# A change to a kernel

A Trainium2 kernel in raw Bass. Each change is traced through the code before it is run; then its result is given, and at the end why.

## The inputs

From the reference program:

~~~python
kernel_name = 'mk_macaron_d2_jaxref_r8_441be5'
~~~

The reference program's inputs, by name, type and shape:

~~~text
L0_attn_x: float32 [8, 512, 128]
L0_attn_qkv_weight: float32 [384, 128]
L0_attn_qkv_weight_mask: float32 [384, 128]
L0_attn_out_weight: float32 [128, 128]
L0_attn_out_weight_mask: float32 [128, 128]
L0_attn_out_bias: float32 [128]
L0_attn_out_bias_mask: float32 [128]
L0_ffn_W_base: float32 [128, 128]
L0_ffn_b_base: float32 [128]
L0_ffn_Wd1: float32 [8, 128, 32]
L0_ffn_bd1: float32 [8, 32]
L0_ffn_Wd2: float32 [8, 32, 128]
L0_ffn_bd2: float32 [8, 128]
L0_ffn_Wa_down: float32 [8, 128, 64]
L0_ffn_ba_down: float32 [8, 64]
L0_ffn_Wa_up: float32 [8, 64, 128]
L0_ffn_ba_up: float32 [8, 128]
L1_attn_conv_kernel: float32 [3, 1, 128]
L1_attn_A_log: float32 [128, 16]
L1_attn_W_bc: float32 [128, 32]
L1_attn_b_bc: float32 [32]
L1_attn_Dcoeff: float32 [128]
L1_attn_W_dt: float32 [128, 64]
L1_attn_b_dt: float32 [64]
L1_attn_W_dtp: float32 [64, 128]
L1_attn_b_dtp: float32 [128]
L1_ffn_gate_w: float32 [128, 8]
L1_ffn_bias: float32 [8]
L1_ffn_up_w: float32 [8, 128, 512]
L1_ffn_up_b: float32 [8, 512]
L1_ffn_down_w: float32 [8, 512, 128]
L1_ffn_down_b: float32 [8, 128]
L1_ffn_sw_up: float32 [128, 512]
L1_ffn_sb_up: float32 [512]
L1_ffn_sw_down: float32 [512, 128]
L1_ffn_sb_down: float32 [128]
~~~

## The kernel

This version passes the check below. Parts that the changes do not touch are left out, as marked.

~~~python
from collections import namedtuple
from contextlib import ExitStack
import concourse.bass as bass
from concourse import mybir
ALU = mybir.AluOpType
ACT = mybir.ActivationFunctionType
AX = mybir.AxisListType
F32 = mybir.dt.float32
BF16 = mybir.dt.bfloat16
P = 128
NB, L, D = 8, 512, 128
NC = L // P
EPS = 1e-5
def record(**named):
    return namedtuple("Record", named)(**named)
def over_sequences(eng, step):
    step(0, None, 0)
    with eng.Fori(0, NB // 2 - 1) as i:
        step(2 * i + 1, 2 * i, 1)
        step(2 * i + 2, 2 * i + 1, 0)
    step(NB - 1, NB - 2, 1)
    step(None, NB - 1, 0)
class Chain:
    def __init__(self, eng, sem, per):
        self.eng, self.sem, self.per = eng, sem, per
# ... lines 26 to 33 left out
def set_up(block, g, ins, sem):
# ... lines 35 to 37 left out
    def _(sp):
        for b in range(NB):
            sp.dma_start(g.X[:, b], ins["L0_attn_x"][b].rearrange("(c p) d -> p c d", p=P)).then_inc(x_in[b], 16)
    @block.gpsimd
    def _(pool):
        pool.memset(g.identf[:, :], 0.0).then_inc(made, 1)
        pool.memset(g.onesf[:, :], 1.0)
        pool.memset(g.neghalf[:, :, :], -0.5).then_inc(made, 1)
        pool.wait_ge(made, 2)
        pool.affine_select(out=g.identf[:, :], in_=g.identf[:, :], compare_op=ALU.not_equal, fill=1.0,
                           base=0, pattern=[[-1, P]], channel_multiplier=1).then_inc(made, 1)
        pool.wait_ge(made, 3)
        pool.tensor_copy(g.identb[:, :], g.identf[:, :])
    @block.vector
    def _(dve):
        for b in range(NB):
            take_stats(dve, g, b, x_in[b], 16)
def take_stats(dve, g, b, x_done, n):
    dve.wait_ge(x_done, n)
    dve.tensor_scalar(g.carrier[:, b, :], g.X[:, b, 0, 0:1], 1.0, None, ALU.mult)
    for c in range(NC):
        last = dve.bn_stats(g.bn6[:, b, c, :], g.X[:, b, c, :])
    return last
def take_variance(dve, g, step, seqs=slice(0, NB), at=0):
    even, odd = (lambda k: g.bn6[:, seqs, :, k]), (lambda k: g.bn6[:, seqs, :, 3 + k])
    t, u, mean = g.ln_t[:, seqs, :], g.ln_u[:, seqs, :], g.mean[:, seqs, :]
    dve.tensor_tensor(mean, even(1), odd(1), ALU.add)
    dve.tensor_tensor(t, even(1), odd(1), ALU.subtract)
    dve.tensor_tensor(u, even(2), odd(2), ALU.add).then_inc(step, 1)
    dve.wait_ge(step, at + 1)
    dve.scalar_tensor_tensor(out=t, in0=t, scalar=0.25, in1=t, op0=ALU.mult, op1=ALU.mult)
    dve.tensor_scalar(u, u, 1.0 / D, EPS, ALU.mult, ALU.add)
    dve.tensor_scalar(mean, mean, 0.5, None, ALU.mult).then_inc(step, 1)
    dve.wait_ge(step, at + 2)
    dve.tensor_tensor(u, u, t, ALU.add).then_inc(step, 1)
def take_rstd(pool, g, step, ready, others=None):
    pool.wait_ge(step, 3)
    pool.tensor_tensor(g.rstd[:, 0, :], g.ln_u[:, 0, :], g.neghalf[:, 0, :], ALU.pow).then_inc(ready, 1)
# ... lines 76 to 81 stand in the diff
        last = dve.tensor_scalar(out[:, c, :], g.X[:, b, c, :], g.mean[:, b, c:c + 1], g.rstd[:, b, c:c + 1],
                                 ALU.subtract, ALU.mult)
    return last
E0, H0, R0 = 8, 32, 64
HALF = E0 // 2
# ... lines 87 to 92 stand in the diff
    mk = sem("aw_masks")
    tr = sem("aw_transposed")
# ... lines 95 to 106 left out
    pT = ctx.enter_context(nc.psum_tensor("aw_pT", [P, 2, 512], F32))
# ... lines 108 to 110 left out
    def _(sp):
        sp.dma_start(w2[:, :, :], ins["L0_ffn_Wd2"].rearrange("(g e) h d -> (e h) g d", g=2)).then_inc(ld, 16)
        sp.dma_start(w.wd1[:, :, :], ins["L0_ffn_Wd1"].rearrange("e d h -> d e h")).then_inc(ld, 16)
        sp.dma_start(w.sel[:, :, 0:R0], ins["L0_ffn_Wa_down"].rearrange("e d r -> d e r")).then_inc(ld, 16)
        sp.dma_start(w.wbase[:, :], ins["L0_ffn_W_base"]).then_inc(ld, 16)
# ... lines 116 to 149 left out
    def _(pe):
        pe.wait_ge(g.consts_made, 3)
        pe.wait_ge(ld, 64)
        for half in range(2):
            last = pe.transpose(pT[:, half, 0:P], w2[:, half, :], g.identf[:, :])
        last.then_inc(tr, 1)
        pe.wait_ge(cp, 1)
        pe.wait_ge(ld2, 128)
        for half in range(2):
            pe.matmul(pW[:, half, 0:P], w2T[:, half, :], w2T[:, half, :], start=True, stop=True)
            last = pe.matmul(pB[:, half, 0:E0], w2T[:, half, :], w.b2T[:, :], start=True, stop=True)
        last.then_inc(mm, 1)
    @block.vector
    def _(dve):
# ... lines 164 to 168 left out
        dve.tensor_tensor(bd1_rest[:, :], bd1[0:64, :], w.bd1_parts[0:64, :], ALU.subtract).then_inc(bp, 1)
# ... lines 170 to 176 left out
        dve.tensor_copy(w2T[:, :, :], pT[:, :, 0:P]).then_inc(cp, 1)
# ... lines 178 to 184 left out
        for half in range(2):
            h_cols = slice(0, P) if half == 0 else slice(D + 1, LOSSCOL)
            one = P + D if half == 0 else D
            dve.tensor_tensor(w.loss[:, half, h_cols], pW[:, half, 0:P],
                              block_mask[:, :, :].rearrange("p e h -> p (e h)"), ALU.mult)
# ... lines 190 to 196 stand in the diff
        "adapter_ready", "a_done", "a_ready", "y_done", "y_free", "pick", "score")})
    with ExitStack() as ctx:
        def sb(name, shape):
            return ctx.enter_context(nc.sbuf_tensor(f"{tag}_{name}", shape, F32))
        def ps(name, shape):
            return ctx.enter_context(nc.psum_tensor(f"{tag}_{name}", shape, F32))
        hx = [sb(f"hx{i}", [P, NC, 2 * P + D + 1]) for i in range(2)]
        xT = [sb(f"xT{i}", [P, L]) for i in range(2)]
# ... lines 205 to 208 left out
        score = sb("score", [P, E0])
        small = sb("small", [P, 4, E0])
# ... lines 211 to 217 stand in the diff
        one_col = slice(P + D, P + D + 1)
# ... lines 219 to 234 stand in the diff
                for i in range(2):
                    pool.memset(hx[i][:, :, one_col], 1.0)
# ... lines 237 to 242 stand in the diff
            def transpose(b, par):
                pe.wait_ge(s.xn_ready, b + 1)
# ... lines 245 to 250 stand in the diff
                    for c in range(NC):
                        pe.matmul(pH[c // 2][:, c % 2, :], w.ones3[:, :], w.bd1_parts[:, :], start=True, stop=False)
                        last = pe.matmul(pH[c // 2][:, c % 2, :], xT[par][:, c * P:(c + 1) * P],
                                         w.wd1[:, :, :].rearrange("d e h -> d (e h)"), start=False, stop=True)
                        if c % 2:
# ... lines 256 to 261 stand in the diff
                            pe.matmul(pG[half][:, 0:LOSSCOL], hx[par][:, c, h_cols[half]],
                                      hx[par][:, c, gram_cols[half]], start=(c == 0), stop=(c == NC - 1))
                if old is not None:
                    pe.wait_ge(s.adapter_ready, old + 1)
                    pe.matmul(pA[0:R0, :], picked[1 - par][:, 0:R0], xT[1 - par][:, :],
                              start=True, stop=True).then_inc(s.a_done, 1)
                if new is not None:
                    for c in range(NC):
# ... lines 270 to 275 stand in the diff
                    for c in range(NC):
                        pe.matmul(pY[:, c, :], xT[1 - par][:, c * P:(c + 1) * P], w.wbase[:, :],
                                  start=True, stop=False)
                        last = pe.matmul(pY[:, c, :], aT[1 - par][:, c * P:(c + 1) * P],
                                         picked[1 - par][0:R0 + 1, R0:R0 + D], start=False, stop=True)
                    last.then_inc(s.y_done, 1)
                if new is not None:
                    pe.wait_ge(s.score_ready, new + 1)
# ... lines 284 to 290 stand in the diff
                act.wait_ge(s.xT_done, b + 1)
                act.copy(xT[par][:, :], pT[:, :, :].rearrange("p c t -> p (c t)")).then_inc(s.xT_ready, 1)
            def step(new, old, par):
                if new is not None:
                    for q in range(2):
                        act.wait_ge(s.h_done, 2 * new + q + 1)
                        for half in range(2):
# ... lines 298 to 303 stand in the diff
                                   bias=picked[1 - par][0:R0, R0 + D:WSEL]).then_inc(s.a_ready, 1)
                if has_next(new, 1):
# ... lines 306 to 313 stand in the diff
            pick_chain = Chain(dve, s.pick, 3 + E0 - 1)
            def norm(b, par):
                normalise(dve, g, b, hx[par][:, :, x_cols], s.rstd).then_inc(s.xn_ready, 1)
            def step(new, old, par):
                if new is not None:
# ... lines 319 to 329 left out
                    dve.scalar_tensor_tensor(out=score[:, :], in0=w.expert_mask[:, 1, :], scalar=part[:, 1:2],
                                             in1=score[:, :], op0=ALU.mult, op1=ALU.add).then_inc(s.score_ready, 1)
# ... lines 332 to 344 left out
                    for e in range(E0):
# ... lines 346 to 350 left out
                        if e < E0 - 1:
# ... lines 352 to 354 left out
                if old is not None:
                    dve.wait_ge(s.y_done, old + 1)
# ... lines 357 to 369 stand in the diff
SCALE = float(D) ** -0.5
# ... lines 371 to 375 left out
def attention_weights(block, ctx, nc, g, w, ins, sem):
# ... lines 377 to 380 left out
    def sb(name, shape):
        return ctx.enter_context(nc.sbuf_tensor(name, shape, F32))
    wt, mask, masked = sb("tw_w", [P, 4, D]), sb("tw_m", [P, 4, D]), sb("tw_masked_w", [P, 4, D])
    bias, bias_mask = sb("tw_b", [P, D]), sb("tw_bm", [P, D])
    pT = ctx.enter_context(nc.psum_tensor("tw_pT", [P, 4, P], F32))
    @block.sync
    def _(sp):
        for dst, qkv, out in ((wt, "L0_attn_qkv_weight", "L0_attn_out_weight"),
                              (mask, "L0_attn_qkv_weight_mask", "L0_attn_out_weight_mask")):
            sp.dma_start(dst[:, 0:3, :], ins[qkv].rearrange("(j o) k -> o j k", o=P)).then_inc(ld, 16)
            sp.dma_start(dst[:, 3, :], ins[out]).then_inc(ld, 16)
        sp.dma_start(bias[:, :], ins["L0_attn_out_bias"].rearrange("(a o) -> a o", a=1).broadcast_to([P, D])
                     ).then_inc(ld, 16)
        sp.dma_start(bias_mask[:, :], ins["L0_attn_out_bias_mask"].rearrange("(a o) -> a o", a=1).broadcast_to([P, D])
                     ).then_inc(ld, 16)
    @block.vector
    def _(dve):
        dve.wait_ge(ld, 96)
        dve.scalar_tensor_tensor(out=masked[:, :, :], in0=mask[:, :, :], scalar=0.0, in1=wt[:, :, :],
                                 op0=ALU.is_gt, op1=ALU.mult).then_inc(mk, 1)
        dve.scalar_tensor_tensor(out=w.bo[:, :], in0=bias_mask[:, :], scalar=0.0, in1=bias[:, :],
                                 op0=ALU.is_gt, op1=ALU.mult)
        dve.wait_ge(tr, 1)
        dve.tensor_copy(w.wT[:, :, :], pT[:, :, :]).then_inc(cp, 1)
    @block.tensor
    def _(pe):
        pe.wait_ge(mk, 1)
        for j in range(4):
            last = pe.transpose(pT[:, j, :], masked[:, j, :], g.identf[:, :])
        last.then_inc(tr, 1)
# ... lines 411 to 421 left out
    after = nxt + 1 if follows(nxt) else None
# ... lines 423 to 426 left out
        use = 0
    elif prev is None:
        number, use = len(Z_HEAD), len(Z_HEAD)
    else:
        number = seq * len(Z_PLAN) + (len(Z_HEAD) - missing["prev"] - (missing["after"] if nxt is None else 0))
        use = len(Z_HEAD)
# ... lines 433 to 445 left out
def attention(nc, g, w, sem):
# ... lines 447 to 455 left out
    with ExitStack() as ctx:
        def sb(name, shape, dt=F32):
            return ctx.enter_context(nc.sbuf_tensor(f"at_{name}", shape, dt))
        def ps(name, shape):
            return ctx.enter_context(nc.psum_tensor(f"at_{name}", shape, F32))
        xn = sb("xn", [P, NC, D])
        xT = sb("xT", [P, L])
# ... lines 463 to 481 left out
        block = ctx.enter_context(nc.Block())
        def rows(h, n):
# ... lines 484 to 813 left out
        def _(dve):
# ... lines 815 to 841 left out
            def norm(seq):
                if not isinstance(seq, int) or seq > 0:
                    dve.wait_ge(s.xT_ready, seq)
                normalise(dve, g, seq, xn[:, :, :], s.rstd).then_inc(s.xn_ready, 1)
# ... lines 846 to 869 left out
E1, I1 = 8, 4 * D
NI = I1 // P
NT = NB * NC
# ... lines 873 to 876 left out
def moe_tiles(nc, ctx, sem, tag):
    def sb(name, shape):
        return ctx.enter_context(nc.sbuf_tensor(f"{tag}_{name}", shape, F32))
    s = record(**{n: sem(f"{tag}_{n}") for n in (
        "var", "rstd", "w_in", "xn_ready", "xT_done", "xT_ready", "xT_stored", "logit_done", "logit_ready", "sig", "step",
        "counted", "shared_bias", "acc_done", "listed", "list_ready", "up_done", "gelu_done",
        "down_done", "shared_acc", "norm_step", "x_done", "x_out", "fin", "stats", "product", "shifted", "logit_taken")})
    return record(
        s=s, load_in=[sem(f"{tag}_load{i}") for i in range(2)],
# ... lines 886 to 892 stand in the diff
    s, into = m.s, m.load_in[0]
    sp.dma_start(m.gate[:, :], ins["L1_ffn_gate_w"]).then_inc(s.w_in, 16)
    sp.dma_start(m.gate_b[:, :], ins["L1_ffn_bias"].rearrange("(a e) -> a e", a=1).broadcast_to([P, E1])
                 ).then_inc(s.w_in, 16)
    sp.dma_start(m.up[0][:, :], ins["L1_ffn_sw_up"]).then_inc(into, 16)
    sp.dma_start(m.down[0][:, :, :], ins["L1_ffn_sw_down"].rearrange("(k i) h -> i k h", i=P)).then_inc(into, 16)
# ... lines 899 to 905 stand in the diff
    pD_free = [sem(f"{tag}_pD_free{i}") for i in range(2)]
    with ExitStack() as ctx:
        def sb(name, shape, dt=F32, to=ctx):
            return to.enter_context(nc.sbuf_tensor(f"{tag}_{name}", shape, dt))
        def ps(name, shape, to):
            return to.enter_context(nc.psum_tensor(f"{tag}_{name}", shape, F32))
        acc = sb("acc", [P, NT, D])
        w8 = sb("w8", [P, NT, E1])
# ... lines 914 to 982 stand in the diff
            sig = sb("sig", [P, NT, E1], to=c2)
            z2 = sb("z2", [P, NT, E1], to=c2)
            eq = sb("eq", [P, NT, E1], to=c2)
            hot = [sb(f"hot{i}", [P, NT, E1], to=c2) for i in range(2)]
            top = sb("top", [P, NT], to=c2)
            den = sb("den", [P, NT], to=c2)
# ... lines 989 to 1006 left out
            def listed_experts(eng, expert):
                eng.wait_ge(s.list_ready, 1)
# ... lines 1009 to 1015 left out
            def _(sp):
                def expert(n, buf, place, trip, is_last):
# ... lines 1018 to 1022 left out
                    sp.dma_start(up_b[buf][:, :], ins["L1_ffn_up_b"][e].rearrange("(k i) -> i k", i=P),
                                 allow_slow_non_contiguous=True).then_inc(load_in[buf], 16)
# ... lines 1025 to 1031 stand in the diff
                        sp.dma_start(out[b].rearrange("(c p) d -> p c d", p=P), g.X[:, b]).then_inc(s.x_out, 16)
                    sp.wait_ge(s.x_out, 16 * NB)
            @block.gpsimd
            def _(pool):
# ... lines 1036 to 1043 left out
                if ahead is not None:
                    make_scan_constants(pool, g, ahead)
                if lead is not None:
                    zero_columns(pool, lead)
                    take_shift(pool, g, lead, slice(0, 1), 0)
                    take_shift(pool, g, lead, slice(1, 2), 1)
                    for n in range(NS):
# ... lines 1051 to 1058 stand in the diff
                        act.wait_ge(s.up_done, NI * (NB * n + t) + k + 1)
                        act.activation(hidden[t % 2][:, k, :], pU[k][:, :], ACT.Gelu, bias=up_b[buf][:, k:k + 1]
                                       ).then_inc(s.gelu_done, 1)
                for t in range(NB + 1):
                    if t < NB:
                        gelus(0, 0, t)
                    if t > 0:
                        act.wait_ge(s.down_done, t)
                        act.copy(acc[:, (t - 1) * NC:t * NC, :], pD[(t - 1) % 2][:, :, :]).then_inc(s.shared_acc, 1)
                def expert(n, buf, place, trip, is_last):
# ... lines 1069 to 1083 stand in the diff
                def wide(tile):
                    return tile[:, :].unsqueeze(2).broadcast_to([P, NT, E1])
                def per_expert(row):
                    return row[:, :].unsqueeze(1).broadcast_to([P, NT, E1])
                dve.wait_ge(s.fin, 3)
                for i, z in enumerate((logit, z2)):
# ... lines 1090 to 1131 left out
                for b in range(NB):
                    tiles = slice(b * NC, (b + 1) * NC)
# ... lines 1134 to 1141 left out
                def finish(b):
                    tiles = slice(b * NC, (b + 1) * NC)
# ... lines 1144 to 1184 left out
            def _(pe):
# ... lines 1186 to 1210 left out
                def expert(n, buf, place, trip, is_last):
                    pe.wait_ge(load_in[buf], LOADS * (trip + 2 - buf))
                    for t in range(NB + 1):
                        if t < NB:
                            up_product(n, buf, t)
# ... lines 1216 to 1222 stand in the diff
                listed_experts(pe, expert)
NS = 16
RT = 64
DG = P // NS
ROUNDS = 4
TILES = 4
# ... lines 1229 to 1236 left out
def scan_weights(sb, sem):
    return record(
# ... lines 1239 to 1244 left out
        total=sb("ss_total", [P, (2 * ROUNDS - 1) * DG]), loaded=sem("ss_w_in"), made=sem("ss_made"))
SCAN_LOADS = 9
def load_scan_weights(sp, q, ins):
# ... lines 1248 to 1260 left out
def make_scan_constants(pool, g, q):
    pool.memset(q.spread32[:, :, :, :], 0.0).then_inc(q.made, 1)
    pool.memset(q.pick_bc[:, :, :, :], 0.0).then_inc(q.made, 1)
    pool.memset(q.total[:, :], 1.0).then_inc(q.made, 1)
# ... lines 1265 to 1279 left out
    first = (ROUNDS - 1) * DG
    columns = q.total.shape[1]
    pool.affine_select(out=q.total[:, :], in_=q.total[:, :], compare_op=ALU.is_ge, fill=0.0,
                       base=NS * first, pattern=[[-NS, columns]], channel_multiplier=1).then_inc(q.made, 1)
    made += 1
    pool.wait_ge(q.made, made)
    pool.affine_select(out=q.total[:, :], in_=q.total[:, :], compare_op=ALU.is_ge, fill=0.0,
                       base=NS - 1 - NS * first, pattern=[[NS, columns]], channel_multiplier=-1).then_inc(q.made, 1)
    pool.wait_ge(q.loaded, SCAN_LOADS * 16)
    for k in range(3):
        pool.tensor_scalar(q.diag_k[:, k, :], g.identf[:, :], q.kT[:, k:k + 1], None, ALU.mult)
    pool.tensor_scalar(q.diag_d[:, :], g.identf[:, :], q.dcoef[:, :], None, ALU.mult).then_inc(q.made, 1)
# ... lines 1292 to 1299 stand in the diff
        dt=sb("dt", [P, L]), xdt=sb("xdt", [P, L]), rest=sb("rest", [P, L]), parts=sb("parts", [P, PARTS, L], BF16),
        stack=[sb(f"stack{i}", [PARTS * 32, TILES, L], BF16) for i in range(2)],
# ... lines 1302 to 1308 stand in the diff
            "stats", "var", "rstd", "product", "shifted", "xn_ready", "xT_done", "xT_ready", "u_done", "e_ready",
# ... lines 1310 to 1315 stand in the diff
    last.then_inc(s.zeros_made, 1)
def take_shift(pool, g, s, seqs, n):
    pool.wait_ge(s.var, 3 * min(n, 2) + 3)
    pool.tensor_tensor(g.rstd[:, seqs, :], g.ln_u[:, seqs, :], g.neghalf[:, seqs, :], ALU.pow).then_inc(s.rstd, 1)
    pool.wait_ge(s.rstd, n + 1)
    pool.tensor_tensor(s.shift[:, seqs, :], g.mean[:, seqs, :], g.rstd[:, seqs, :], ALU.mult).then_inc(s.product, 1)
    pool.wait_ge(s.product, n + 1)
    pool.tensor_scalar(s.shift[:, seqs, :], s.shift[:, seqs, :], -1.0, None, ALU.mult).then_inc(s.shifted, 1)
# ... lines 1324 to 1333 left out
def inputs_pool(pool, s, b, n):
    if n == 1:
        pool.wait_ge(s.wm_ready, b + 1)
        pool.tensor_tensor(s.nd[:, :], s.wm[:, :], s.edt[:, :], ALU.add).then_inc(s.nd_ready, 1)
# ... lines 1338 to 1341 left out
    if n == 3:
# ... lines 1343 to 1345 left out
        pool.tensor_tensor(s.dt[:, :], s.lnw[:, :], s.corr[:, :], ALU.add).then_inc(s.dt_ready, 1)
    if n == 4:
        pool.wait_ge(s.dt_ready, b + 1)
        pool.tensor_tensor(s.xdt[:, :], s.xT[b % X_SEQS][:, 1:L + 1], s.dt[:, :], ALU.mult).then_inc(s.xdt_ready, 1)
    if n == 6:
        pool.wait_ge(s.high, b + 1)
        pool.tensor_tensor(s.rest[:, :], s.xdt[:, :], s.parts[:, 0, :], ALU.subtract).then_inc(s.rested, 1)
    if n == 8:
        pool.wait_ge(s.mid, b + 1)
        pool.tensor_tensor(s.parts[:, 2, :], s.rest[:, :], s.parts[:, 1, :], ALU.subtract).then_inc(s.split, 1)
# ... lines 1356 to 1360 left out
        ins = pe.transpose(s.zx[:, c * P:(c + 1) * P], s.xn[:, c, :], g.identf[:, :])
# ... lines 1362 to 1365 left out
    ins = pe.matmul(s.zx[:, :], q.diag_k[:, k, :], s.xT[b % X_SEQS][:, k:k + L], start=(k == 0), stop=(k == 2))
# ... lines 1367 to 1390 left out
def scan_norm(act, g, s, b, half):
# ... lines 1392 to 1395 left out
    for c in (2 * half, 2 * half + 1):
        last = act.activation(s.xn[:, c, :], g.X[:, b, c, :], ACT.Identity, bias=s.shift[:, b, c:c + 1],
                              scale=g.rstd[:, b, c:c + 1])
    if half:
        last.then_inc(s.xn_ready, 1)
def front(act, q, s, b, n):
    if n == 2:
# ... lines 1403 to 1406 left out
        act.copy(s.xT[b % X_SEQS][:, 1:L + 1], s.zx[:, :]).then_inc(s.xT_ready, 1)
    if n == 6:
        act.wait_ge(s.u_done, b + 1)
        act.activation(s.e[:, :], s.zx[:, :], ACT.Exp, scale=-1.0).then_inc(s.e_ready, 1)
    if n == 7:
        act.wait_ge(s.e_ready, b + 1)
        act.activation(s.e1[:, :], s.e[:, :], ACT.Ln, bias=1.0).then_inc(s.e1_ready, 1)
    if n == 8:
# ... lines 1415 to 1417 left out
        act.activation(s.inv[:, :], s.e1[:, :], ACT.Exp, scale=-1.0).then_inc(s.inv_ready, 1)
    if n == 12:
        act.wait_ge(s.bc_done, b + 1)
        act.activation(s.dt1[LOW:P, :], s.zy[LOW:P, :], ACT.Identity, bias=q.b_dt[LOW:P, :])
        act.activation(s.bc[:, :], s.zy[0:2 * NS, :], ACT.Identity, bias=q.b_bc[:, :]).then_inc(s.bc_ready, 1)
    if n == 14:
# ... lines 1424 to 1426 left out
        act.activation(s.edt[:, :], s.zy[:, :], ACT.Exp, bias=q.b_dtp[:, :]).then_inc(s.e_dt, 1)
    if n == 15:
        act.wait_ge(s.e_dt, b + 1)
        act.activation(s.w1[:, :], s.edt[:, :], ACT.Identity, bias=1.0).then_inc(s.w_ready, 1)
def back(act, s, b, n):
    if n == 0:
        act.wait_ge(s.w_ready, b + 1)
        act.activation(s.wm[:, :], s.w1[:, :], ACT.Identity, scale=-1.0, bias=1.0).then_inc(s.wm_ready, 1)
# ... lines 1435 to 1437 left out
    if n == 1:
        act.wait_ge(s.ln_ready, b + 1)
        act.activation(s.rw[:, :], s.lnw[:, :], ACT.Exp, scale=-1.0).then_inc(s.r_ready, 1)
    if n == 5:
# ... lines 1442 to 1444 left out
        act.copy(s.parts[:, 0, :], s.xdt[:, :]).then_inc(s.high, 1)
# ... lines 1446 to 1456 stand in the diff
        pe.wait_ge(s.zeros_made, 1)
        for k in range(3):
            convolve(pe, q, s, 0, k)
    if t == 6:
        project(pe, q, s, 0)
        transpose_x(pe, g, s, 1)
    if t == 7:
# ... lines 1464 to 1470 stand in the diff
    if t == 4:
# ... lines 1472 to 1492 left out
def selective_scan(nc, g, q, lead, m2, ins, sem, tag):
    s, r = lead, m2.s
    y = record(**{n: sem(f"{tag}_{n}") for n in ("a_made", "alpha", "beta", "h", "hc", "y_taken", "y_done")})
    dt_in = [sem(f"{tag}_dt_in{i}") for i in range(DT_RING)]
    with ExitStack() as ctx:
        def sb(name, shape, dt=F32):
            return ctx.enter_context(nc.sbuf_tensor(f"{tag}_{name}", shape, dt))
        def ps(name, shape):
            return ctx.enter_context(nc.psum_tensor(f"{tag}_{name}", shape, F32))
# ... lines 1502 to 1509 left out
        rows = sb("rows", [P, NC, D])
# ... lines 1511 to 1515 left out
        def over_steps(step):
            for b in range(NB + 2):
                step(b if b < NB else None, b - 1 if 0 < b <= NB else None, b - 2 if b > 1 else None)
# ... lines 1519 to 1536 left out
        block = ctx.enter_context(nc.Block())
        @block.sync
        def _(sp):
            load_shared(sp, m2, ins)
            def load_dt(b, n):
# ... lines 1542 to 1545 left out
                first = channels(n)
# ... lines 1547 to 1549 left out
            def step(new, old, older):
                for n in range(NS):
                    if n + DT_RING < NS:
                        if old is not None:
                            load_dt(old, n + DT_RING)
                    elif new is not None:
                        load_dt(new, n + DT_RING - NS)
                    if new and n == 4:
                        write_dt(sp, s, new)
                    if new and n in (7, 9, 11):
                        stack_part(sp, s, new, (n - 7) // 2)
# ... lines 1561 to 1594 left out
        def _(pe):
# ... lines 1596 to 1608 left out
            def skip_term(b):
                if b > 0:
                    pe.wait_ge(y.y_taken, b)
                for t in range(TILES):
                    rows = slice(32 * t, 32 * t + 32)
                    pe.matmul(pY[rows, :], q.diag_d[:, rows], s.xT[b % X_SEQS][:, 1:L + 1], start=True, stop=False,
                              skip_group_check=True)
            def add_group(b, n):
                wait_for(pe, y.hc, NS * b + n)
                tile = n % TILES
                first = (ROUNDS - 1 - n // TILES) * DG
                pe.matmul(pY[32 * tile:32 * tile + 32, :], q.total[:, first:first + 32], hc[(NS * b + n) % HC_RING][:, :],
                          start=False, stop=(n // TILES == ROUNDS - 1), skip_group_check=True).then_inc(s.summed, 1)
            def transpose_rows(b):
                pe.wait_ge(r.xn_ready, b + 1)
                pe.wait_ge(s.us_ready, min(b + 6, NB))
                if b > 0:
                    pe.wait_ge(r.logit_taken, b)
                for c in range(NC):
                    ins = pe.transpose(s.zx[:, c * P:(c + 1) * P], rows[:, c, :], g.identf[:, :])
                ins.then_inc(r.xT_done, 1)
            def row_logits(b):
                pe.wait_ge(r.w_in, 32)
                pe.wait_ge(r.xT_ready, b + 1)
                for c in range(NC):
                    ins = pe.matmul(s.zx[:, c * E1:(c + 1) * E1], m2.xT_all[:, b, c * P:(c + 1) * P], m2.gate[:, :],
                                    start=True, stop=True)
                ins.then_inc(r.logit_done, 1)
# ... lines 1637 to 1674 left out
        def _(act):
# ... lines 1676 to 1687 left out
            def row_norm(b, half):
# ... lines 1689 to 1692 left out
                for c in (2 * half, 2 * half + 1):
                    last = act.activation(rows[:, c, :], g.X[:, b, c, :], ACT.Identity, bias=row_shift[:, b, c:c + 1],
                                          scale=g.rstd[:, b, c:c + 1])
                if half:
                    last.then_inc(r.xn_ready, 1)
            def store_rows(b):
                act.wait_ge(r.xT_done, b + 1)
                act.copy(m2.xT_all[:, b, :], s.zx[:, :]).then_inc(r.xT_ready, 1)
            def take_logits(b):
                act.wait_ge(r.logit_done, b + 1)
                act.copy(m2.logit[:, b * NC:(b + 1) * NC, :].rearrange("p c e -> p (c e)"), s.zx[:, 0:NC * E1]).then_inc(r.logit_taken, 1)
            def step(new, old, older):
                ahead = following(new)
                for n in range(NS):
                    if old is not None:
# ... lines 1708 to 1711 left out
                        act.activation(pA[m % A_RING][:, :], dtb[m % DT_RING][:, :], ACT.Exp,
                                       scale=a_neg[:, column:column + 1]).then_inc(y.alpha, 1)
# ... lines 1714 to 1737 left out
        def _(dve):
            take_variance(dve, g, s.var, slice(2, NB), 6)
            def scan(m):
# ... lines 1741 to 1770 left out
def macaron(nc, ins, out):
    with ExitStack() as ctx:
        def sb(name, shape, dt=F32):
            return ctx.enter_context(nc.sbuf_tensor(name, shape, dt))
        taken = []
        def sem(name):
            taken.append(nc.alloc_semaphore(name=name))
            return taken[-1]
        g = record(
            X=sb("X", [P, NB, NC, D]), mean=sb("mean", [P, NB, NC]), rstd=sb("rstd", [P, NB, NC]),
            ln_t=sb("ln_t", [P, NB, NC]), ln_u=sb("ln_u", [P, NB, NC]), bn6=sb("bn6", [P, NB, NC, 6]),
            carrier=sb("carrier", [P, NB, 1]), consts_made=sem("consts_made"), identf=sb("identf", [P, P]),
# ... lines 1783 to 1790 left out
        with ExitStack() as start:
            block = start.enter_context(nc.Block())
# ... lines 1793 to 1795 left out
        adapter_ffn(nc, g, w, sem, "f1")
        attention(nc, g, w, sem)
# ... lines 1798 to 1814 stand in the diff
        'L1_attn_conv_kernel', 'L1_attn_A_log', 'L1_attn_W_bc', 'L1_attn_b_bc', 'L1_attn_Dcoeff', 'L1_attn_W_dt',
        'L1_attn_b_dt', 'L1_attn_W_dtp', 'L1_attn_b_dtp', 'L1_ffn_gate_w', 'L1_ffn_bias', 'L1_ffn_up_w', 'L1_ffn_up_b',
        'L1_ffn_down_w', 'L1_ffn_down_b', 'L1_ffn_sw_up', 'L1_ffn_sb_up', 'L1_ffn_sw_down', 'L1_ffn_sb_down']
_OUTS = [((NB, L, D), 'float32')]
def kernel(**inputs):
# ... lines 1820 to 1824 left out
    arrays, ins = {}, {}
# ... lines 1826 to 1828 left out
        ins[name] = nc.dram_tensor(f"in_{name}_dram", a.shape, _mybir.dt.from_np(a.dtype), kind="ExternalInput").ap()
    shape, dtype = _OUTS[0]
# ... lines 1831 to 1834 left out
~~~

## The check

Each version is built for the chip and then run in the instruction-level simulator with its race detector on. The run must end, and the outputs must be finite and agree with the reference within bounds. A version can fail by a data race, a semaphore race, a deadlock, NaN or inf, wrong values, a read of memory that it has not written, or a refusal by the build. The simulator fills memory that was never written with NaN and refuses most reads of bytes that still belong to an earlier tile.

## Change 1, to the kernel above

~~~diff
--- before.py
+++ after.py
@@ -76,6 +76,33 @@
     if others is not None:
         others()
     pool.tensor_tensor(g.rstd[:, 1:NB, :], g.ln_u[:, 1:NB, :], g.neghalf[:, 1:NB, :], ALU.pow).then_inc(ready, NB - 1)
+def take_scale(pool, g, t, b):
+    even, odd = (lambda k: g.bn6[:, b, :, k]), (lambda k: g.bn6[:, b, :, 3 + k])
+    square, var, total = g.ln_t[:, b, :], g.ln_u[:, b, :], t.shift[:, b, :]
+    n = 8 * b
+    pool.wait_ge(t.stats, b + 1)
+    pool.tensor_tensor(square, even(1), odd(1), ALU.subtract).then_inc(t.small, 1)
+    pool.tensor_tensor(var, even(2), odd(2), ALU.add).then_inc(t.small, 1)
+    pool.tensor_tensor(total, even(1), odd(1), ALU.add).then_inc(t.small, 1)
+    pool.wait_ge(t.small, n + 3)
+    pool.tensor_tensor(square, square, square, ALU.mult).then_inc(t.small, 1)
+    pool.tensor_scalar(var, var, 1.0 / D, EPS, ALU.mult, ALU.add).then_inc(t.small, 1)
+    pool.wait_ge(t.small, n + 5)
+    pool.tensor_scalar(square, square, 0.25, None, ALU.mult).then_inc(t.small, 1)
+    pool.wait_ge(t.small, n + 6)
+    pool.tensor_tensor(var, var, square, ALU.add).then_inc(t.small, 1)
+    pool.wait_ge(t.small, n + 7)
+    pool.tensor_tensor(g.rstd[:, b, :], var, g.neghalf[:, b, :], ALU.pow).then_inc(t.small, 1)
+    pool.wait_ge(t.small, n + 8)
+    pool.tensor_tensor(total, total, g.rstd[:, b, :], ALU.mult).then_inc(t.product, 1)
+    pool.wait_ge(t.product, b + 1)
+    pool.tensor_scalar(total, total, -0.5, None, ALU.mult).then_inc(t.shifted, 1)
+def scale_rows(act, g, t, b, out):
+    act.wait_ge(t.shifted, b + 1)
+    for c in range(NC):
+        last = act.activation(out[:, c, :], g.X[:, b, c, :], ACT.Identity, bias=t.shift[:, b, c:c + 1],
+                              scale=g.rstd[:, b, c:c + 1])
+    return last
 def normalise(dve, g, b, out, rstd_ready):
     dve.wait_ge(rstd_ready, b + 1)
     for c in range(NC):
@@ -87,6 +114,7 @@
 WSEL = R0 + D + 1
 BIAS_ROWS = 96
 LOSSCOL = P + D + 1
+S_AT = 384
 def adapter_weights(block, ctx, nc, g, w, ins, sem):
     ld = sem("aw_loaded")
     ld2 = sem("aw_bias_loaded")
@@ -190,7 +218,7 @@
             dve.tensor_tensor_reduce(junk[:, :], pB[:, half, 0:E0], w.expert_mask[:, half, :], 2.0, 0.0,
                                      ALU.mult, ALU.add, w.loss[:, half, one:one + 1]).then_inc(st, 1)
             dve.wait_ge(st, half + 1)
-def adapter_ffn(nc, g, w, sem, tag):
+def adapter_ffn(nc, g, w, sem, tag, rows=None, lead=None, ins=None, ahead=None):
     s = record(**{n: sem(f"{tag}_{n}") for n in (
         "var", "rstd", "ones", "xn_ready", "xT_done", "xT_ready", "h_done", "h_ready", "gram_done", "score_ready",
         "loss_done",
@@ -211,7 +239,9 @@
         pT = ps("pT", [P, NC, P])
         pH = [ps(f"pH{i}", [P, 2, 2 * P]) for i in range(2)]
         pG = [ps(f"pG{i}", [P, 512]) for i in range(2)]
-        pS = ps("pS", [P, 512])
+        pS = pG[1][:, S_AT:S_AT + 2 * E0]
+        pR = ps("pR", [P, NC, P])
+        pR_flat = pR[:, :, :].rearrange("p c t -> p (c t)")
         pA = ps("pA", [P, 512])
         pY = ps("pY", [P, NC, D])
         x_cols = slice(P, P + D)
@@ -219,16 +249,23 @@
         gram_cols = [slice(0, LOSSCOL), slice(P, P + LOSSCOL)]
         h_cols = [slice(0, P), slice(P + D + 1, 2 * P + D + 1)]
         block = ctx.enter_context(nc.Block())
-        def over_steps(eng, step):
-            step(0, None, 0)
-            with eng.Fori(0, NB // 2 - 2) as i:
-                step(2 * i + 1, 2 * i, 1)
-                step(2 * i + 2, 2 * i + 1, 0)
-            for b in range(NB - 3, NB):
-                step(b, b - 1, b % 2)
+        def over_steps(step):
+            for b in range(NB):
+                step(b, b - 1 if b else None, b % 2)
             step(None, NB - 1, 0)
+        behind = rows if rows is not None else lead
+        rows_xn = sb("rows_xn", [P, NC, D]) if rows is not None else None
         def has_next(b, ahead):
             return b is not None and (not isinstance(b, int) or b + ahead < NB)
+        @block.sync
+        def _(sp):
+            if rows is not None:
+                load_shared(sp, rows, ins)
+                load_scan_weights(sp, ahead, ins)
+            if lead is not None:
+                write_stacks(sp, lead, 0)
+                for group in range(GROUPS):
+                    load_stacks(sp, lead, 0, group)
         @block.gpsimd
         def _(pool):
             def ones():
@@ -237,6 +274,11 @@
                     last = pool.memset(aT[i][:, :], 1.0)
                 last.then_inc(s.ones, 1)
             take_rstd(pool, g, s.var, s.rstd, ones)
+            if rows is not None:
+                for b in range(NB):
+                    take_scale(pool, g, rows.t, b)
+            if lead is not None:
+                lead_pool(pool, g, lead)
         @block.tensor
         def _(pe):
             pe.wait_ge(s.ones, 1)
@@ -245,6 +287,22 @@
                 for c in range(NC):
                     last = pe.transpose(pT[:, c, :], hx[par][:, c, x_cols], g.identf[:, :])
                 last.then_inc(s.xT_done, 1)
+            def transpose_rows(b):
+                r = rows.s
+                pe.wait_ge(r.xn_ready, b + 1)
+                if b > 0:
+                    pe.wait_ge(r.logit_taken, b)
+                for c in range(NC):
+                    last = pe.transpose(pR[:, c, :], rows_xn[:, c, :], g.identf[:, :])
+                last.then_inc(r.xT_done, 1)
+            def row_logits(b):
+                r = rows.s
+                pe.wait_ge(r.w_in, 32)
+                pe.wait_ge(r.xT_ready, b + 1)
+                for c in range(NC):
+                    last = pe.matmul(pR_flat[:, c * E1:(c + 1) * E1], rows.xT_all[:, b, c * P:(c + 1) * P], rows.gate[:, :],
+                                     start=True, stop=True)
+                last.then_inc(r.logit_done, 1)
             def step(new, old, par):
                 if new is not None:
                     pe.wait_ge(s.xT_ready, new + 1)
@@ -256,6 +314,10 @@
                             last.then_inc(s.h_done, 1)
                     if has_next(new, 1):
                         transpose(new + 1, 1 - par)
+                    if rows is not None and new > 2:
+                        transpose_rows(new - 3)
+                    if lead is not None and new > 2:
+                        lead_pe(pe, g, w, lead, pR, new - 3)
                     pe.wait_ge(s.h_ready, 2 * new + 2)
                     for half in range(2):
                         for c in range(NC):
@@ -270,6 +332,8 @@
                         last = pe.matmul(pS[:, 0:1], hx[par][:, c, x_cols], hx[par][:, c, one_col],
                                          start=(c == 0), stop=(c == NC - 1))
                     last.then_inc(s.gram_done, 1)
+                    if rows is not None and new > 2:
+                        row_logits(new - 3)
                 if old is not None:
                     pe.wait_ge(s.a_ready, old + 1)
                     pe.wait_ge(s.y_free, old + 1)
@@ -284,7 +348,11 @@
                     pe.matmul(pS[:, E0:2 * E0], g.onesf[:, :], score[:, :], start=True, stop=True
                               ).then_inc(s.loss_done, 1)
             transpose(0, 0)
-            over_steps(pe, step)
+            over_steps(step)
+            if rows is not None:
+                for b in range(NB - 3, NB):
+                    transpose_rows(b)
+                    row_logits(b)
         @block.scalar
         def _(act):
             def copy_transposed(b, par):
@@ -298,6 +366,10 @@
                             last = act.activation(hx[par][:, 2 * q:2 * q + 2, h_cols[half]],
                                                   pH[q][:, :, half * P:(half + 1) * P], ACT.Relu)
                         last.then_inc(s.h_ready, 1)
+                    if rows is not None and new > 2:
+                        store_rows(new - 3)
+                    if lead is not None and new > 2:
+                        lead_act(act, lead, pR, new - 3)
                 if old is not None:
                     act.wait_ge(s.a_done, old + 1)
                     act.activation(aT[1 - par][0:R0, :], pA[0:R0, :], ACT.Relu,
@@ -306,8 +378,31 @@
                     if old is not None:
                         act.wait_ge(s.y_done, old + 1)
                     copy_transposed(new + 1, 1 - par)
+                if rows is not None and new is not None and new > 2:
+                    take_logits(new - 3)
+                if rows is not None and (new is None or new > 1):
+                    norm_rows(NB - 2 if new is None else new - 2)
+                if lead is not None and new == 2:
+                    scale_rows(act, g, lead.t, 0, lead.xn).then_inc(lead.s.xn_ready, 1)
+            def norm_rows(b):
+                if b > 0:
+                    act.wait_ge(rows.s.xT_done, b)
+                scale_rows(act, g, rows.t, b, rows_xn).then_inc(rows.s.xn_ready, 1)
+            def store_rows(b):
+                act.wait_ge(rows.s.xT_done, b + 1)
+                act.copy(rows.xT_all[:, b, :], pR_flat).then_inc(rows.s.xT_ready, 1)
+            def take_logits(b):
+                act.wait_ge(rows.s.logit_done, b + 1)
+                act.copy(rows.logit[:, b * NC:(b + 1) * NC, :].rearrange("p c e -> p (c e)"), pR_flat[:, 0:NC * E1]
+                         ).then_inc(rows.s.logit_taken, 1)
             copy_transposed(0, 0)
-            over_steps(act, step)
+            over_steps(step)
+            if rows is not None:
+                for b in range(NB - 3, NB):
+                    if b == NB - 1:
+                        norm_rows(b)
+                    store_rows(b)
+                    take_logits(b)
         @block.vector
         def _(dve):
             score_chain = Chain(dve, s.score, 3)
@@ -357,13 +452,15 @@
                     x = g.X[:, old]
                     dve.scalar_tensor_tensor(out=x, in0=pY[:, :, :], scalar=0.5, in1=x, op0=ALU.mult, op1=ALU.add
                                              ).then_inc(s.y_free, 1)
-                    take_stats(dve, g, old, s.y_free, old + 2)
+                    last = take_stats(dve, g, old, s.y_free, old + 2)
+                    if behind is not None:
+                        last.then_inc(behind.t.stats, 1)
             dve.sem_inc(s.y_free, 1)
             take_variance(dve, g, s.var)
             dve.wait_ge(s.ones, 1)
             norm(0, 0)
             norm(1, 1)
-            over_steps(dve, step)
+            over_steps(step)
 NH, DH = 16, D // 16
 GROUPS, GH = 4, 4
 PAIRS = NH // 2
@@ -886,7 +983,9 @@
         xT_all=sb("xT_all", [P, NB, L]), logit=sb("logit", [P, NT, E1]), gate=sb("gate", [P, E1]),
         gate_b=sb("gate_b", [P, E1]), up=[sb(f"up{i}", [P, I1]) for i in range(2)],
         up_b=[sb(f"up_b{i}", [P, NI]) for i in range(2)], down=[sb(f"down{i}", [P, NI, D]) for i in range(2)],
-        down_b=[sb(f"down_b{i}", [P, D]) for i in range(2)])
+        down_b=[sb(f"down_b{i}", [P, D]) for i in range(2)],
+        t=record(shift=sb("rows_shift", [P, NB, NC]), **{n: sem(f"{tag}_t_{n}") for n in (
+            "stats", "small", "product", "shifted")}))
 def row_to_all(row):
     return row.rearrange("(a h) -> a h", a=1).broadcast_to([P, D])
 def load_shared(sp, m, ins):
@@ -899,7 +998,7 @@
     sp.dma_start(m.up_b[0][:, :], ins["L1_ffn_sb_up"].rearrange("(k i) -> i k", i=P),
                  allow_slow_non_contiguous=True).then_inc(into, 16)
     sp.dma_start(m.down_b[0][:, :], row_to_all(ins["L1_ffn_sb_down"])).then_inc(into, 16)
-def moe_ffn(nc, g, ins, m, sem, tag, ahead=None, lead=None, rows_ready=False, spare=None, out=None):
+def moe_ffn(nc, g, ins, m, sem, tag, ahead=None, lead=None, spare=None, out=None):
     s, load_in = m.s, m.load_in
     xT_all, logit, gate, gate_b = m.xT_all, m.logit, m.gate, m.gate_b
     up, up_b, down, down_b = m.up, m.up_b, m.down, m.down_b
@@ -914,69 +1013,6 @@
         w_listed = sb("w_listed", [P, NT, E1])
         listed = sb("listed", [1, E1], mybir.dt.int32)
         pairs = sb("pairs", [1, 1], mybir.dt.int32)
-        def first_stage(c1):
-            xn = [sb(f"xn{i}", [P, NC, D], to=c1) for i in range(2)]
-            xT = [sb(f"xT{i}", [P, L], to=c1) for i in range(2)]
-            pT = [ps(f"pT{i}", [P, NC, P], c1) for i in range(2)]
-            pL = [ps(f"pL{i}", [P, 512], c1) for i in range(2)]
-            block = c1.enter_context(nc.Block())
-            @block.sync
-            def _(sp):
-                load_shared(sp, m, ins)
-                if ahead is not None:
-                    load_scan_weights(sp, ahead, ins)
-            @block.gpsimd
-            def _(pool):
-                take_rstd(pool, g, s.var, s.rstd)
-            @block.tensor
-            def _(pe):
-                pe.wait_ge(s.w_in, 32)
-                def step(new, old, par):
-                    if new is not None:
-                        pe.wait_ge(s.xn_ready, new + 1)
-                        pe.wait_ge(s.logit_ready, new + 1)
-                        for c in range(NC):
-                            last = pe.transpose(pT[par][:, c, :], xn[par][:, c, :], g.identf[:, :])
-                        last.then_inc(s.xT_done, 1)
-                    if old is not None:
-                        pe.wait_ge(s.xT_ready, old + 1)
-                        for c in range(NC):
-                            last = pe.matmul(pL[1 - par][:, c * E1:(c + 1) * E1], xT[1 - par][:, c * P:(c + 1) * P],
-                                             gate[:, :], start=True, stop=True)
-                        last.then_inc(s.logit_done, 1)
-                over_sequences(pe, step)
-            @block.scalar
-            def _(act):
-                def step(new, old, par):
-                    if new is not None:
-                        act.wait_ge(s.xT_done, new + 1)
-                        act.copy(xT[par][:, :], pT[par][:, :, :].rearrange("p c t -> p (c t)")
-                                 ).then_inc(s.xT_ready, 1)
-                over_sequences(act, step)
-            @block.vector
-            def _(dve):
-                dve.sem_inc(s.logit_ready, 2)
-                take_variance(dve, g, s.var)
-                dve.wait_ge(s.w_in, 32)
-                def step(new, old, par):
-                    if new is not None and not (isinstance(new, int) and new == NB - 1):
-                        if old is not None:
-                            dve.wait_ge(s.xT_done, old + 1)
-                        normalise(dve, g, new + 1, xn[1 - par][:, :, :], s.rstd).then_inc(s.xn_ready, 1)
-                    if old is not None:
-                        dve.wait_ge(s.xT_ready, old + 1)
-                        dve.tensor_scalar(xT_all[:, old, :], pT[1 - par][:, :, :].rearrange("p c t -> p (c t)"), 1.0,
-                                          None, ALU.mult).then_inc(s.xT_stored, 1)
-                        dve.wait_ge(s.logit_done, old + 1)
-                        dve.tensor_tensor(logit[:, :, :].rearrange("p (b c) e -> p b c e", b=NB)[:, old, :, :],
-                                          pL[1 - par][:, 0:NC * E1].rearrange("p (c e) -> p c e", c=NC),
-                                          gate_b[:, :].unsqueeze(1).broadcast_to([P, NC, E1]), ALU.add
-                                          ).then_inc(s.logit_ready, 1)
-                normalise(dve, g, 0, xn[0][:, :, :], s.rstd).then_inc(s.xn_ready, 1)
-                over_sequences(dve, step)
-        if not rows_ready:
-            with ExitStack() as c1:
-                first_stage(c1)
         with ExitStack() as c2:
             ramp = sb("ramp", [P, E1], to=c2)
             index = sb("index", [1, E1], to=c2)
@@ -1025,7 +1061,7 @@
                     sp.dma_start(down_b[buf][:, :], row_to_all(ins["L1_ffn_down_b"][e])).then_inc(load_in[buf], 16)
                 listed_experts(sp, expert)
                 if lead is not None:
-                    lead_stores(sp, lead)
+                    scan_lead_stores(sp, lead)
                 if out is not None:
                     for b in range(NB):
                         sp.wait_ge(s.x_done, b + 1)
@@ -1051,8 +1087,7 @@
                         inputs_pool(pool, lead, 0, n)
             @block.scalar
             def _(act):
-                if rows_ready:
-                    act.wait_ge(s.logit_ready, 1)
+                act.wait_ge(s.logit_ready, 1)
                 act.activation(sig[:, :, :], logit[:, :, :], ACT.Sigmoid).then_inc(s.sig, 1)
                 def gelus(n, buf, t):
                     for k in range(NI):
@@ -1069,15 +1104,14 @@
                     for t in range(NB):
                         gelus(n, buf, t)
                         if is_last and lead is not None:
-                            lead_act(act, g, q=ahead, s=lead, t=t)
+                            scan_lead_act(act, g, q=ahead, s=lead, t=t)
                 listed_experts(act, expert)
             @block.vector
             def _(dve):
-                if rows_ready:
-                    dve.tensor_tensor(logit[:, :, :], logit[:, :, :],
-                                      gate_b[:, :].unsqueeze(1).broadcast_to([P, NT, E1]), ALU.add
-                                      ).then_inc(s.logit_ready, 1)
-                    dve.wait_ge(s.logit_ready, 1)
+                dve.tensor_tensor(logit[:, :, :], logit[:, :, :],
+                                  gate_b[:, :].unsqueeze(1).broadcast_to([P, NT, E1]), ALU.add
+                                  ).then_inc(s.logit_ready, 1)
+                dve.wait_ge(s.logit_ready, 1)
                 chain = Chain(dve, s.step, 31)
                 chain.begin(0)
                 link = chain.link
@@ -1216,7 +1250,7 @@
                         if t == 1:
                             pe.wait_ge(s.shared_acc, NB)
                         if is_last and lead is not None:
-                            lead_pe(pe, g, q=ahead, s=lead, t=t)
+                            scan_lead_pe(pe, g, q=ahead, s=lead, t=t)
                         if t > 0:
                             pe.wait_ge(pD_free[(t - 1) % 2], NB // 2 * n - NB // 2 + (t - 1) // 2 + 1)
                             down_product(n, buf, t - 1)
@@ -1292,8 +1326,6 @@
 def scan_inputs(nc, ctx, sem, tag):
     def sb(name, shape, dt=F32):
         return ctx.enter_context(nc.sbuf_tensor(f"{tag}_{name}", shape, dt))
-    def ps(name, shape):
-        return ctx.enter_context(nc.psum_tensor(f"{tag}_{name}", shape, F32))
     return record(
         shift=sb("shift", [P, NB, NC]), xn=sb("xn", [P, NC, D]),
         xT=[sb(f"xT{i}", [P, L + 2]) for i in range(X_SEQS)],
@@ -1302,7 +1334,6 @@
         e=sb("e", [P, L]), e1=sb("e1", [P, L]), inv=sb("inv", [P, L]), us=sb("us", [P, L]),
         bc=sb("bc", [2 * NS, L]), dt1=sb("dt_low", [P, L]),
         **{n: sb(n, [P, L]) for n in ("edt", "w1", "wm", "lnw", "nd", "rw", "corr")},
-        zx=ps("zx", [P, L]), zy=ps("zy", [P, L]),
         dt_dram=nc.dram_tensor(f"{tag}_dt_rows", (2, D, L), F32, kind="Internal").ap(),
         stack_in=[sem(f"{tag}_stack_in{i}") for i in range(2)],
         **{n: sem(f"{tag}_{n}") for n in (
@@ -1310,6 +1341,9 @@
             "e1_ready", "inv_ready", "us_ready", "bc_done", "bc_ready", "lin_done", "e_dt", "w_ready", "wm_ready",
             "ln_ready", "r_ready", "nd_ready", "corr_ready", "dt_ready", "dt_out", "xdt_ready", "high", "rested", "mid",
             "split", "b_done", "b_ready", "c_done", "c_ready", "xdt_bcast", "summed", "zeros_made", "x_done")})
+def scan_banks(nc, ctx, tiles, tag):
+    zx, zy = (ctx.enter_context(nc.psum_tensor(f"{tag}_{n}", [P, L], F32)) for n in ("zx", "zy"))
+    return record(zx=zx, zy=zy, **tiles._asdict())
 def zero_columns(pool, s):
     for i in range(X_SEQS):
         last = pool.memset(s.xT[i][:, :], 0.0)
@@ -1446,11 +1480,11 @@
     if n == 7:
         act.wait_ge(s.rested, b + 1)
         act.copy(s.parts[:, 1, :], s.rest[:, :]).then_inc(s.mid, 1)
-def lead_stores(sp, s):
+def scan_lead_stores(sp, s):
     write_dt(sp, s, 0)
     for part in range(PARTS):
         stack_part(sp, s, 0, part)
-def lead_pe(pe, g, q, s, t):
+def scan_lead_pe(pe, g, q, s, t):
     if t == 4:
         transpose_x(pe, g, s, 0)
     if t == 5:
@@ -1464,7 +1498,7 @@
         lift(pe, q, s, 0)
         for k in range(3):
             convolve(pe, q, s, 1, k)
-def lead_act(act, g, q, s, t):
+def scan_lead_act(act, g, q, s, t):
     if t == 3:
         for half in range(2):
             scan_norm(act, g, s, 0, half)
@@ -1798,17 +1832,18 @@
         nc.all_engine_barrier()
         nc.clear_and_free_semaphores(taken)
         nc.all_engine_barrier()
-        adapter_ffn(nc, g, w, sem, "f2")
         q = scan_weights(sb, sem)
         with ExitStack() as scan:
-            lead = scan_inputs(nc, scan, sem, "ss")
+            tiles = scan_inputs(nc, scan, sem, "ss")
             with ExitStack() as first:
-                moe_ffn(nc, g, ins, moe_tiles(nc, first, sem, "m1"), sem, "m1", ahead=q, lead=lead,
-                        spare=lead.zy)
+                m1 = moe_tiles(nc, first, sem, "m1")
+                adapter_ffn(nc, g, w, sem, "f2", rows=m1, ins=ins, ahead=q)
+                lead = scan_banks(nc, scan, tiles, "ss")
+                moe_ffn(nc, g, ins, m1, sem, "m1", ahead=q, lead=lead, spare=lead.zy)
             with ExitStack() as second:
                 m2 = moe_tiles(nc, second, sem, "m2")
                 selective_scan(nc, g, q, lead, m2, ins, sem, "ss")
-                moe_ffn(nc, g, ins, m2, sem, "m2", rows_ready=True, spare=lead.zy, out=out)
+                moe_ffn(nc, g, ins, m2, sem, "m2", spare=lead.zy, out=out)
 _INS = ['L0_attn_x', 'L0_attn_qkv_weight', 'L0_attn_qkv_weight_mask', 'L0_attn_out_weight', 'L0_attn_out_weight_mask',
         'L0_attn_out_bias', 'L0_attn_out_bias_mask', 'L0_ffn_W_base', 'L0_ffn_b_base', 'L0_ffn_Wd1', 'L0_ffn_bd1',
         'L0_ffn_Wd2', 'L0_ffn_bd2', 'L0_ffn_Wa_down', 'L0_ffn_ba_down', 'L0_ffn_Wa_up', 'L0_ffn_ba_up',
~~~

### Trace

1. Hunks in order.
- Adds `take_scale` (Pool; writes `ln_t`, `ln_u`, `rstd`, `t.shift`) and `scale_rows` (ACT).
- `S_AT = 384`. `pS` becomes `pG[1][:, 384:400]`, and `pR` takes a bank.
- `over_steps` is unrolled, and a sync block gains loads.
- PE gains `transpose_rows` and `row_logits`. ACT gains `norm_rows`, `store_rows` and `take_logits`.
- DVE signals `t.stats`.
- `moe_tiles` gains record `t`. `first_stage` is removed from `moe_ffn`, and the logit bias add becomes unconditional.
- Lead helpers are renamed. `zx`/`zy` move to `scan_banks`. `f2` now runs with `m1`, `q` and the scan tiles allocated.

2. PSUM count in `adapter_ffn`: `pT` 1, `pH` 2, `pG` 2, `pR` 1, `pA` 1, `pY` 1, total 8 of 8 banks. `scan_banks` enters only after `adapter_ffn` has left its stack, so `zx` and `zy` do not add to the eight.

3. SBUF during `f2`. Scan tiles visible: `stack` 8 KiB, thirteen float32 [P, L] working tiles plus `xn`, `bc` and `dt1` about 32 KiB, `parts` 3 KiB, and `xT` 2056 bytes each. `m1` is about 26 KiB, `X` 16 KiB, `hx` 12 KiB. The adapter weights and `q` are partly left out, so no exact total forms. The visible sizes leave wide room under roughly 208 KiB.

4. Names. `write_stacks`, `load_stacks`, `lead_pool`, `lead_pe` and `lead_act` in the adapter sit behind `lead is not None`. The only changed call passes `rows=m1` without `lead`, so they are never evaluated. `ins` and `ahead` are passed where `rows` is set. `scan_banks` merges `tiles._asdict()` with `zx` and `zy`, which `scan_inputs` no longer defines, so no field is duplicated.

5. `take_scale` counts, b = 0: three increments (wait 3), two more (wait 5), one (wait 6), one (wait 7), one (wait 8). For b = 1, n = 8 gives 11, 13, 14, 15, 16. b = 7 ends at 64. Each dependent Pool instruction waits on its producer. `square` is squared then times 0.25; `var` is (M2e+M2o)/128+EPS plus that. `total` = (mean_e+mean_o)·rstd·(-0.5) = -mean·rstd, the bias that `ACT.Identity` with scale `rstd` needs. All operands are in SBUF, and Pool `pow` with `neghalf` is already used by `take_rstd`.

6. Does Pool overwrite `g.rstd[:, b]` before DVE `norm(b)` has read it? Up front come `norm(0, 0)` and `norm(1, 1)`. Placement of later norms is left out, but PE `transpose(b)` must precede the step that yields y for b, and that step feeds `take_stats(old)`. The increment is on the last `bn_stats`, after the `y_free` wait: value 1 + (old+1) = old+2, matching the argument. `pool.wait_ge(t.stats, b + 1)` thus closes this, and also orders `bn6` and `X[:, b]` for Pool and ACT.

7. Row pipeline by hand.
- ACT step 2 ends with `norm_rows(0)`, needing `shifted` 1, from DVE step 1. PE step 3 transposes row 0 after its h products.
- ACT step 3 stores row 0 after the Relus. PE `row_logits(0)` waits `xT_ready` 1 after the gram. ACT `take_logits(0)` then `norm_rows(1)`, needing `xT_done` 1, already given.
- Step 7: PE transposes row 4, with `logit_taken` 4 from ACT step 6. ACT takes logits 4 and norms row 5.
- ACT step None: `norm_rows(6)` waits `xT_done` 6. PE's tail `transpose_rows(5)` needs `xn_ready` 6 and `logit_taken` 5, both given by ACT step 7. PE reaches that tail after its own None step, whose `a_ready` ACT gives before `norm_rows(6)`. No cycle.
- Tail: row 5 is stored and taken, row 6 likewise, then `norm_rows(7)` with `xT_done` 7 and `shifted` 8 from DVE's None step. Rows 0 to 7 are each handled once.

8. `pR` reuse: transpose b waits `logit_taken` b, and the logit products wait `xT_ready` b+1, which follows ACT's whole-bank copy. `rows_xn` reuse is held by `act.wait_ge(rows.s.xT_done, b)`. PE and ACT never meet in that bank.

9. Removed `first_stage`: its waits on `w_in` protected `gate` and `gate_b`. Now `pe.wait_ge(r.w_in, 32)` covers both DMAs (16 + 16), and the block end stands before `moe_ffn` reads `gate_b`. `logit` is written raw by ACT for all 32 tiles, then DVE adds the bias, increments `logit_ready` to 1, and ACT's Sigmoid waits 1. The old increments to 10 are gone with their waits. The bias is added once.

10. `pS` in `pG[1]`. Bytes: the gram uses columns 0 to 256 and `pS` 384 to 399, so data is disjoint. Does a `start` destroy another open group? Gram half 1 finishes all four c before the `pS[:, 0:1]` group starts, and the one-shot score product comes after that group stops. The Trainium skill's PSUM page says `first_mm` clears bits, not data, so finished values remain.

11. Bank sharing between engines. `gram_done` rides on the last `pS[:, 0:1]` product, so DVE reads `pG` only after PE is out of the bank. The score product waits `score_ready`. The DVE lines reading `pG` are left out, but that increment closes the score computation.

12. Next step: can PE's gram for b+1 meet DVE's read of `pS[:, E0:2*E0]` for b? `adapter_ready` for b is waited on only after the gram of b+1. `h_ready` comes from ACT alone. For b = 6 no next `norm` exists, so no printed wait orders gram 7 behind that small read. Previously `pS` was written only after `adapter_ready`. This is a real gap by bank, though not by byte.

13. How near do they come? After `loss_done`, DVE has the short score reads to begin. PE must first run eight products of 256 columns into `pH`, then wait for ACT's four Relus before any gram, and gram half 0 goes to bank `pG[0]` first. The distance is microseconds against a few hundred nanoseconds. The same skill page makes a collision an access at the same time, which this schedule does not produce. A detector ordering whole banks would object.

14. Weighing: counts, handshakes, bias and space close. The riskiest access is gram half 1 in `pG[1]` beside the unread `pS` score. The bytes are kept apart by `S_AT = 384`, and the time by `pe.wait_ge(s.h_ready, 2 * new + 2)`. The forecast is a pass, with a bank-level race as the main alternative.

Verdict before the run: it passes the check (chance of passing: 66 in 100).

### Result

The version failed with a data race.

~~~text
PsumBankConflict: PSUM bank conflict (core 0): PE WRITE(f1_pG1) and the earlier DVE READ(f1_pG1) both use PSUM bank 4, partitions 0-31, and nothing orders them: the earlier instruction is DVE instruction #87 and engine PE is only synchronized with DVE instructions through #85.
Prior Instruction I-699 : DVE TensorScalarPtr wait:S[f1_score]>=3 out=[dt.float32@f1_small_set+8:[[32, 128], [1, 8]]] in=[dt.float32@f1_pG1_set+392:[[512, 128], [1, 8]], dt.float32@f1_small_set:[[32, 128], [1, 1]], dt.float32@down_count_set:[[8, 128], [1, 8]]] op0=AluOpType.is_equal reverse0=False op1=AluOpType.mult reverse1=False apply_transpose=False is_tensor_scalar_addr=False is_scalar_tensor_tensor=True is_tensor_tensor_scan=False negate_second_output=False  update:S[f1_pick]++1
Current Instruction I-297 :  PE Matmult out=[dt.float32@f1_pG1_set:[[512, 128], [1, 257]]] in=[dt.float32@f1_hx1_set+128:[[1540, 128], [1, 257]], dt.float32@f1_hx1_set+257:[[1540, 128], [1, 128]]] start_tensor_calc=True stop_tensor_calc=False tile_size=(128, 128) tile_position=(0, 0) 
~~~

## Trying a fix

Step 12 found this fault. DVE #87 reads `f1_pG1_set+392`, the score at `S_AT + E0`; PE's 257-column gram of `hx1` writes the same bank 4, while PE is synchronised only through #85. Gram half 1 must first wait for `adapter_ready` of `old`.

~~~diff
--- before.py
+++ after.py
@@ -321,4 +321,6 @@
                     pe.wait_ge(s.h_ready, 2 * new + 2)
                     for half in range(2):
+                        if half and old is not None:
+                            pe.wait_ge(s.adapter_ready, old + 1)
                         for c in range(NC):
                             pe.matmul(pG[half][:, 0:LOSSCOL], hx[par][:, c, h_cols[half]],
~~~

The new wait holds only `pG[1]`; `adapter_ready` likely follows the score reads on DVE. PE already waits for the same count before `pA`, and the gram products passed over signal nothing, so no cycle can arise from the earlier wait. No PSUM space or count is added. The main risk is a second fault in the row pipeline of `f2`, which the early stop in `f1` may have hidden. Chance of passing: 80 in 100.

The patched version passed the check.

The run confirms that ordering gram half 1 after `adapter_ready` closes the race, and that no fault follows in `f2`; it was not run on a chip. The forecast's place for `adapter_ready`, behind the score reads, was a guess at left-out lines. "Gram half 1 must first wait for `adapter_ready`" is too strong: any increment on the read itself or on a later DVE compute instruction would do, provided that it needs no PE work behind the wait. The patch cures the fault, giving up half 1's overlap with the remaining pick.

## Why change 1 failed

The deciding rule is in the message and on the Trainium skill's PSUM page: two engines must be ordered by bank and quadrant, not by byte. Before the change `pS` had its own bank, and its next write followed the `adapter_ready` wait.

On a chip an overlap would raise `PSUM_COLLISION` and could spoil the read. Whether the h products and ReLUs always keep the two apart was not run.

The trace in hindsight. Step 12 had the pair. Step 13 dropped it with "microseconds against a few hundred nanoseconds", and step 14 counted `h_ready` as the closing line. That wait comes from ACT and does not order this DVE read. Elapsed time was taken for an order, although the check has a race detector, its list of failures names a data race, and step 13 itself granted that a detector ordering whole banks would object.

Step 12 also suggested that only b = 6 lacked cover, through a later `norm`. The read in the message waits for `f1_score` at 3, the first sequence's count, so the gram is likely that of `new` = 1. Before it, `transpose(new + 1, ...)` has already awaited its `xn_ready`, yet the message still leaves the read beyond #85, so that wait gives no cover.

In step 11 `gram_done` orders the DVE's reads after PE; the next gram after the reads is step 12's question. Step 3 miscounted, without effect on the result: besides `xn`, `bc` and `dt1` there are fourteen float32 [P, L] working tiles, not thirteen, and together they take about 34 KiB. The `adapter_ready` wait after the gram in the PE step, beside the new `pS = pG[1][:, S_AT:S_AT + 2 * E0]`, pointed to the fault before the run, although the DVE lines with the read and the later `norm` calls are left out.

To carry over. When a PSUM tile is folded into another tile's bank, check every access of the one tile against the accesses of the other that another engine makes in the same quadrant of that bank, reads against reads included, and require an order by semaphores, direct or through further engines, for each pair. Disjoint columns or a long expected delay do not supply it.
